# A change to a kernel

A Trainium2 kernel in raw Bass. Each change is traced through the code before it is run; then its result is given, and at the end why.

## The inputs

The reference program's inputs, by name, type and shape:

~~~text
x: float32 [4, 512, 128]
ctx_1024: float32 [4, 154, 128]
mask_BxS2_ff1: float32 [4, 154]
mask_Bx1xSxS2_ff0: float32 [4, 1, 512, 154]
L0_xattn_wq: float32 [128, 128]
L0_xattn_wk: float32 [128, 128]
L0_xattn_wv: float32 [128, 128]
L0_xattn_wo: float32 [128, 128]
L0_xattn_bo: float32 [128]
L0_xattn_ln_gamma: float32 [128]
L0_xattn_ln_beta: float32 [128]
L1_xattn_sa_wq: float32 [128, 128]
L1_xattn_sa_bq: float32 [128]
L1_xattn_sa_wk: float32 [128, 128]
L1_xattn_sa_bk: float32 [128]
L1_xattn_sa_wv: float32 [128, 128]
L1_xattn_sa_bv: float32 [128]
L1_xattn_sa_wo: float32 [128, 128]
L1_xattn_sa_bo: float32 [128]
L1_xattn_ca_wq: float32 [128, 128]
L1_xattn_ca_bq: float32 [128]
L1_xattn_ca_wk: float32 [128, 128]
L1_xattn_ca_bk: float32 [128]
L1_xattn_ca_wv: float32 [128, 128]
L1_xattn_ca_bv: float32 [128]
L1_xattn_ca_wo: float32 [128, 128]
L1_xattn_ca_bo: float32 [128]
L1_xattn_ln1_g: float32 [128]
L1_xattn_ln1_b: float32 [128]
L1_xattn_ln2_g: float32 [128]
L1_xattn_ln2_b: float32 [128]
L1_xattn_ln3_g: float32 [128]
L1_xattn_ln3_b: float32 [128]
L1_xattn_router_w: float32 [128, 8]
L1_xattn_router_b: float32 [8]
L1_xattn_e_w1: float32 [8, 128, 512]
L1_xattn_e_b1: float32 [8, 512]
L1_xattn_e_w2: float32 [8, 512, 128]
L1_xattn_e_b2: float32 [8, 128]
L2_xattn_ln1_g: float32 [128]
L2_xattn_ln1_b: float32 [128]
L2_xattn_ln2_g: float32 [128]
L2_xattn_ln2_b: float32 [128]
L2_xattn_ln3_g: float32 [128]
L2_xattn_ln3_b: float32 [128]
L2_xattn_a1_wq: float32 [128, 128]
L2_xattn_a1_wk: float32 [128, 128]
L2_xattn_a1_wv: float32 [128, 128]
L2_xattn_a1_wo: float32 [128, 128]
L2_xattn_a1_bo: float32 [128]
L2_xattn_a2_wq: float32 [128, 128]
L2_xattn_a2_wk: float32 [128, 128]
L2_xattn_a2_wv: float32 [128, 128]
L2_xattn_a2_wo: float32 [128, 128]
L2_xattn_a2_bo: float32 [128]
L2_xattn_ff_w1: float32 [128, 1024]
L2_xattn_ff_b1: float32 [1024]
L2_xattn_ff_w2: float32 [512, 128]
L2_xattn_ff_b2: float32 [128]
L2_xattn_d_q1: float32 [1]
L2_xattn_d_k1: float32 [1]
L2_xattn_d_v1: float32 [1]
L2_xattn_d_w1: float32 [1]
L2_xattn_d_q2: float32 [1]
L2_xattn_d_k2: float32 [1]
L2_xattn_d_v2: float32 [1]
L2_xattn_d_w2: float32 [1]
L3_xattn_ln1_w: float32 [128]
L3_xattn_ln2_w: float32 [128]
L3_xattn_Wq: float32 [128, 1024]
L3_xattn_Wk: float32 [128, 256]
L3_xattn_Wv: float32 [128, 256]
L3_xattn_Wo: float32 [1024, 128]
L3_xattn_Wgate: float32 [128, 512]
L3_xattn_Wup: float32 [128, 512]
L3_xattn_Wdown: float32 [512, 128]
~~~

## The kernel

This version passes the check below. Parts that the changes do not touch are left out, as marked.

~~~python
import concourse.bass as bass
import numpy as np
from concourse import mybir
from contextlib import ExitStack
B, TOKENS, CTX, D = 4, 512, 154, 128
P = 128
HEADS, HD = 16, 8
TILES = TOKENS // P
CTX_TAIL = CTX - P
GQ_HEADS, KV_HEADS, GQ_HD = 16, 4, 64
EXPERTS, FF = 8, 512
CH = FF // P
ROUND = 1.5 * 2.0 ** 23
HALF_ROUND = 1024.0
LOWEST = -1.0e30
STEPS = HEADS * 2
# ... lines 17 to 22 stand in the diff
        "L2_xattn_ln3_g", "L2_xattn_ln3_b", "L3_xattn_ln1_w", "L3_xattn_ln2_w"]
ROWS = ["L1_xattn_sa_bv", "L1_xattn_ca_bv",
        "L0_xattn_bo", "L1_xattn_sa_bo", "L1_xattn_ca_bo", "L2_xattn_a1_bo", "L2_xattn_a2_bo", "L2_xattn_ff_b2",
# ... lines 26 to 31 left out
class Attention:
    def __init__(self, index, name, cross, bias=False, masked=False, quant=0, causal=False, grouped=False):
        self.index, self.name, self.cross, self.bias, self.masked = index, name, cross, bias, masked
        self.quant, self.causal, self.grouped = quant, causal, grouped
        self.hT = (1, 2, 3, 5, 6, 8)[index]
        self.quant_base = (index - 3) * STEPS
        self.exact = index < 3
# ... lines 39 to 44 stand in the diff
        self.per_group = len(self.steps) // GROUPS
    def keys(self, p):
        return CTX if self.cross else (2 * P * (p + 1) if self.causal else TOKENS)
    def key_tiles(self, p):
# ... lines 49 to 56 stand in the diff
            if self.cross:
                out.append((g, [[(j, 0, 0, 0)] for j in range(4)] + [[(None, 1, 0, 0)]]))
# ... lines 59 to 65 left out
STACK = len(Q_TERMS) * HD
ATTNS = [Attention(0, "L0", cross=True, masked=True),
# ... lines 68 to 73 left out
UNITS = {i: [(g, b, pieces) for b, (g, units) in enumerate(z) for pieces in units] for i, z in BATCHES.items()}
UNIT_BASE, BATCH_BASE = {}, {}
units_so_far = batches_so_far = steps_so_far = 0
for a in ATTNS:
    a.base = steps_so_far
    steps_so_far += len(a.steps)
    if a.exact:
# ... lines 81 to 83 left out
KEY_BANKS = [(0, 1, 2), (3, 4, 5), (6, 7)]
ALL_STACKS = [len(KEY_BANKS) + PAIRS if a.cross else 2 * PAIRS for a in ATTNS[:3]]
STACK_BASE = [sum(ALL_STACKS[:i]) for i in range(3)]
# ... lines 87 to 97 stand in the diff
    return number, copied
CHUNK, COPIED = count_chunks()
# ... lines 100 to 105 left out
def build(nc, io, out):
    fp32, bf16, fp16, u32 = mybir.dt.float32, mybir.dt.bfloat16, mybir.dt.float16, mybir.dt.uint32
    ALU, ACT, AX = mybir.AluOpType, mybir.ActivationFunctionType, mybir.AxisListType
    ctx = ExitStack()
    with ctx:
        def sb(name, shape, dt=fp32):
            return ctx.enter_context(nc.sbuf_tensor(name, shape, dt))
        def sem(name):
            return ctx.enter_context(nc.semaphore(name))
        ident = sb("ident", [P, P])
        ident_half = sb("ident_half", [P, P], fp16)
# ... lines 117 to 128 left out
        out_scale = sb("out_scale", [P, 2])
# ... lines 130 to 170 left out
        gq_qT = sb("gq_qT", [P, GQ_HEADS // 2, TOKENS])
        gq_o = sb("gq_o", [P, TILES, GQ_HEADS * GQ_HD])
        place = gq_qT[:, :, :].rearrange("p a b -> p (a b)").bitcast(bf16)
# ... lines 174 to 180 left out
        select = {side: sb(f"{side}_select", [P, 3, HEADS, STACK], bf16) for side in "qk"}
# ... lines 182 to 184 left out
        gq_v = sb("gq_v", [P, 2, KV_HEADS * GQ_HD])
        top_rows = gq_v[:, :, :].rearrange("p a b -> p (a b)").bitcast(bf16).rearrange("p (a q) -> p a q", a=2)
# ... lines 187 to 189 left out
        pad_rows = sb("pad_rows", [P, CTX], bf16)
        pad_terms = sb("pad_terms", [P, 3, CTX], bf16)
# ... lines 192 to 197 stand in the diff
        vf = sb("vf", [P, TILES, D])
        o = sb("o", [P, TILES, D])
        acc_sb = [z[:, :, :].rearrange("p a b -> p (a b)") for z in (vf, o)]
        pad_col = sb("pad_col", [P, 2])
        pad_col_add = sb("pad_col_add", [P, 2])
        codes = sb("codes", [P, 2, 2, TOKENS], fp16)
        place = codes[:, :, :, :].rearrange("p a b q -> p (a b q)").bitcast(fp32)
        shifted = place[:, 0:4 * CTX].rearrange("p (a b k) -> p a b k", a=2, b=2)
        turn = place.rearrange("p (a q) -> p a q", a=2)
# ... lines 207 to 216 stand in the diff
        total = sb("total", [P, TILES * HEADS])
        inv_total = sb("inv_total", [P, TILES * HEADS])
        oT = sb("oT", [P, TOKENS])
        gq_oT = gq_qT
        gq_kT = sb("gq_kT", [P, 2, KV_HEADS, CTX])
        ff_h = gq_qT[:, :, :].rearrange("p (a c) q -> p a c q", a=2)
# ... lines 223 to 233 left out
        score = [ctx.enter_context(nc.psum_tensor(f"score{i}", [P, 2, 512], fp32)) for i in range(2)]
        trans = [ctx.enter_context(nc.psum_tensor(f"trans{i}", [P, 512], fp32)) for i in range(2)]
        acc = ctx.enter_context(nc.psum_tensor("acc", [P, 512], fp32))
        misc = ctx.enter_context(nc.psum_tensor("misc", [P, 512], fp32))
# ... lines 238 to 268 left out
        q_ready = sem("q_ready")
        k_ready = sem("k_ready")
# ... lines 271 to 273 left out
        probs_ready = sem("probs_ready")
        inv_ready = sem("inv_ready")
        top_found = sem("top_found")
        codes_ready = sem("codes_ready")
        chunk_raised = sem("chunk_raised")
# ... lines 279 to 285 stand in the diff
        summed = sem("summed")
        parts_ready = sem("parts_ready")
# ... lines 288 to 305 left out
        gq_q_ready = sem("gq_q_ready")
# ... lines 307 to 337 left out
        def load_sequence(sp, one, arrived):
            col_dram = io["mask_BxS2_ff1"][one, :].rearrange("a k -> k a")
            for dst, src in [(x[:, :, :], x_dram[one, :, :, :].rearrange("a p t d -> p (a t) d")),
# ... lines 341 to 347 left out
                sp.dma_start(dst, src).then_inc(arrived, 16)
        with nc.Block() as once:
# ... lines 350 to 364 left out
            def _(act):
                act.wait_ge(weights_in, 16 * len(loads))
                for dst, src in late_loads:
                    act.dma_start(whole(dst), src).then_inc(late_weights_in, 16)
# ... lines 369 to 379 left out
            def _(sp):
                for dst, src in loads:
                    sp.dma_start(dst if isinstance(dst, bass.AP) else whole(dst), src).then_inc(weights_in, 16)
# ... lines 383 to 386 left out
            def _(pool):
# ... lines 388 to 390 left out
                nc.gpsimd.memset(gq_kT[:, :, :, :], 0.0)
                nc.gpsimd.memset(ctxT_tail4[:, :, :], 0.0)
# ... lines 393 to 398 stand in the diff
                nc.gpsimd.memset(v_cols[:, :, :, :], 0.0).then_inc(cleared, 1)
                nc.gpsimd.memset(v_tail[:, :, :], 0.0).then_inc(cleared, 1)
# ... lines 401 to 403 left out
                for i in range(2):
                    nc.gpsimd.memset(wide[:, :, i, :, 16 + HD * i:16 + HD * (i + 1)], 1.0)
            @once.vector
            def _(dve):
# ... lines 408 to 418 left out
                for j in range(4):
                    rows_j = slice(32 * j, 32 * j + CTX_TAIL)
                    for i in range(2):
                        at = i * (P + HD) + 32 * j + 16
# ... lines 423 to 439 left out
        def copy_chunk(copy, s, c, tiles):
            full = [k for k, m in tiles if m == P]
            if full:
                ins = copy(pT[:, s % 2, full[0]:full[-1] + 1, :],
                           trans[c % 2][:, 0:2 * P * len(full)].rearrange("p (k q) -> p k q", q=2 * P))
            if len(full) < len(tiles):
                at = 2 * P * len(full)
                ins = copy(pT[0:CTX_TAIL, s % 2, tiles[-1][0], :], trans[c % 2][0:CTX_TAIL, at:at + 2 * P])
            return ins
        with nc.Fori(0, B) as b:
          with nc.Block() as block:
# ... lines 451 to 460 left out
            def _(pe):
                def raise_tiles(src):
                    for t in range(TILES):
                        ins = nc.tensor.transpose(misc[:, t * P:(t + 1) * P], src[:, t, :], ident[:, :])
                    return ins
# ... lines 466 to 484 left out
                def project_values(a):
# ... lines 486 to 491 left out
                    else:
                        bank = acc if a.exact else trans[1]
# ... lines 494 to 535 left out
                def scores_exact(a, i):
# ... lines 537 to 553 left out
                    for s in range(2):
                        h = 2 * c + s
                        bank = score[i % 2][:, s, :]
# ... lines 557 to 571 left out
                def scores(a, i):
                    p, h = a.steps[i]
                    if i >= 2:
                        pe.wait_ge(top_ready if a.masked else probs_ready,
                                   (a.base if a.masked else a.quant_base) + i - 1)
                    for j in range(2):
                        t = 2 * p + j
                        n = a.keys(p)
                        dst = one_bank(i, j) if a.grouped else score[i % 2][:, j, 0:n]
                        if a.grouped:
                            q, k = gq_qT[:, h // 2, :], gq_kT[:, h % 2, h // (GQ_HEADS // KV_HEADS), :]
                        else:
                            r = 32 * (h // 4)
                            q, k = qT_codes[r:r + 32, :], k4_codes[r:r + 32, h % 4, :]
                        ins = nc.tensor.matmul(dst, q[:, t * P:(t + 1) * P], k[:, 0:n], start=True, stop=True)
                    ins.then_inc(scores_ready, 1)
# ... lines 588 to 599 left out
                def scores_transposed(a, u):
                    g, b, pieces = UNITS[a.index][u]
                    at = UNIT_BASE[a.index] + u
                    if u == 0:
                        pe.wait_ge(stacked["act"], ACT_STACK_BASE[a.index] + (len(KEY_BANKS) + 2 if a.cross else 6))
                    if u >= 2:
                        pe.wait_ge(expT_ready, at - 1)
                    if u == 0 or UNITS[a.index][u - 1][0] != g:
                        pe.wait_ge(top_rows_ready, GROUPS * a.index + g + 1)
                    bank = trans[u % 2]
# ... lines 610 to 629 left out
                def weigh_batch(a, b):
# ... lines 631 to 634 left out
                    if b == 0:
                        pe.wait_ge(v_spread, sum(6 if z.cross else 2 * TILES for z in ATTNS[:a.index + 1]))
# ... lines 637 to 640 left out
                    for n, ((j, k, q0, c0), src) in enumerate(sorted(pieces, key=lambda z: z[0][1])):
                        src = src[:, c0:c0 + TOKENS - q0]
                        if j is None:
                            at = g % 2 * P
# ... lines 645 to 657 left out
                def attend_exact(a):
                    own = not a.cross
# ... lines 660 to 673 left out
                    per = len(UNITS[a.index]) // GROUPS
                    b = 0
                    for g in range(GROUPS):
                        sent = 0
                        for n in range(per):
# ... lines 679 to 691 left out
                            if n == per - 2 and g + 1 < GROUPS:
                                raise_tops(a, g + 1)
                    pe.wait_ge(top_ready, a.base + len(a.steps))
                    raise_norm(a, 0)
                    while b < len(BATCHES[a.index]):
                        weigh_batch(a, b)
                        b += 1
# ... lines 699 to 708 stand in the diff
                            pe.wait_ge(chunk_copied[who], n)
# ... lines 710 to 747 stand in the diff
                                                  gq_o[:, 2 * p + j, c * P:(c + 1) * P], ident[:, :])
                    ins.then_inc(oT_raised, 1)
                    if k:
# ... lines 751 to 785 stand in the diff
                        ins = nc.tensor.matmul(acc_t[:, t, :], oT[:, t * P:(t + 1) * P], attn_w[a.index][:, 3, :],
                                               start=True, stop=True)
                    ins.then_inc(wo_ready, 1)
                def ups(w, c, bank):
                    return nc.tensor.matmul(bank, w[:, c * P:(c + 1) * P], hT[:, :], start=True, stop=True)
                def downs(bank, h, w):
                    for t in range(TILES):
                        for c in range(CH):
                            ins = nc.tensor.matmul(bank[:, t * D:(t + 1) * D], h[:, c, t * P:(t + 1) * P], w[:, c, :],
                                                   start=(c == 0), stop=(c == CH - 1))
                    return ins
                def experts():
# ... lines 798 to 809 left out
                    def down(e):
# ... lines 811 to 813 left out
                        downs(trans[e % 2], ff_h[:, e % 2, :, :], e_w2[:, e, :, :]).then_inc(down_raised, 1)
                    up(0)
                    for e in range(EXPERTS):
# ... lines 817 to 830 left out
                        if e == 5:
                            pe.wait_ge(ctx_normed, 1)
                            raise_context(ctx_n, misc).then_inc(ctxT_raised, 1)
                        down(e)
                def feed_forward(n, w_g, w_u, w_d):
# ... lines 836 to 843 left out
                    downs(trans[0], ff_h[:, 0, :, :], w_d).then_inc(ff_down_raised, 1)
                def grouped_project_context():
                    pe.wait_ge(ctx_nT_ready, 1)
                    for g in range(KV_HEADS):
                        at = slice((g % 2) * CTX, (g % 2 + 1) * CTX)
# ... lines 849 to 857 left out
                def grouped_project():
                    pe.wait_ge(hT_ready, 8)
                    pe.wait_ge(k_ready, 3)
                    for c in range(GQ_HEADS // 2):
# ... lines 862 to 865 left out
                        at = slice(c * P, (c + 1) * P)
# ... lines 867 to 869 left out
                raise_context(ctx_in, trans[0]).then_inc(ctxT_raised, 1)
                raise_tiles(x).then_inc(normedT_raised, 1)
                pe.wait_ge(ctxT_ready, 1)
                for a in ATTNS[:3]:
# ... lines 874 to 876 left out
                    attend_exact(a)
# ... lines 878 to 880 left out
                raise_normed(5)
                own, cross = ATTNS[3:5]
# ... lines 883 to 895 stand in the diff
                feed_forward(0, ff_w1[:, FF:], ff_w1[:, 0:FF], ff_w2)
                grouped_project_context()
                raise_normed(8)
                grouped_project()
                attend(ATTNS[5])
                grouped_wo(GQ_HEADS - 1)
# ... lines 902 to 905 left out
            def _(act):
# ... lines 907 to 932 left out
                def copy_key_bank(a, n):
                    act.wait_ge(select_raised, STACK_BASE[a.index] + n + 1)
                    of, pairs = KEY_BANKS[n], len(KEY_BANKS[n])
                    src = up_bank[n][:, 0:pairs * CTX].rearrange("p (c k) -> p c k", k=CTX)
# ... lines 937 to 945 left out
                def copy_stack(a, n):
                    c = n // 2
                    act.wait_ge(select_raised, STACK_BASE[a.index] + n + 1)
                    bank = up_bank[n] if n < 4 else trans[n % 2] if n < 8 else misc
# ... lines 950 to 956 left out
                def attend_exact(a):
                    units = UNITS[a.index]
                    per = len(units) // GROUPS
                    half = len(BATCHES[a.index]) // 2
                    def copy_acc(x):
                        act.wait_ge(weighed, BATCH_BASE[a.index] + half * (x + 1))
                        nc.scalar.copy(acc_sb[x], acc[:, :]).then_inc(acc_copied, 1)
# ... lines 964 to 968 left out
                    for u, (g, b, pieces) in enumerate(units):
# ... lines 970 to 977 left out
                        nc.scalar.activation(expT[u % SLOTS], trans[u % 2][:, :], ACT.Exp, bias=bias)\
# ... lines 979 to 982 left out
                            copy_query_stack(a, 4 + 2 * g + n)
                        if g + 1 < GROUPS and n == per - 2:
# ... lines 985 to 991 stand in the diff
                            act.wait_ge(top_ready, a.base + i + 1)
                            if i >= 2:
                                if a.quant:
                                    act.wait_ge(codes_ready, a.quant_base + i - 1)
                                else:
                                    act.wait_ge(chunk_raised, CHUNK[a.index, i - 2][-1] + 1)
                            for j in range(2):
                                at = (2 * p + j) * HEADS + h
                                src = shifted[:, i % 2, j, :] if a.masked else score[i % 2][:, j, 0:n]
                                ins = nc.scalar.activation(
                                    probs[:, i % 2, j, 0:n], src, ACT.Exp, bias=minus_top[:, at:at + 1],
# ... lines 1003 to 1009 stand in the diff
                                who, _ = COPIED[c]
# ... lines 1011 to 1021 stand in the diff
                    act.wait_ge(shifted_logits, 1)
                    nc.scalar.activation(route[:, :, :], logits[:, :, :], ACT.Exp).then_inc(route_exp, 1)
                    act.wait_ge(gap_ready, 1)
                    nc.scalar.activation(r2[:, :], r1[:, :], ACT.Exp).then_inc(gap_exp, 1)
                    for e in range(EXPERTS):
# ... lines 1027 to 1033 left out
                        if e == 3:
                            act.wait_ge(combineT_raised, 1)
                            nc.scalar.copy(combineT[:, :], misc[0:EXPERTS, :]).then_inc(combineT_ready, 1)
                        if e == 6:
                            act.wait_ge(ctxT_raised, 2)
                            nc.scalar.activation(ctx_nT[:, :], misc[:, 0:CTX], ACT.Copy, scale=col("L3_xattn_ln1_w"))\
                                .then_inc(ctx_nT_ready, 1)
                def gates(n, func):
                    for c in range(CH):
                        act.wait_ge(gate_raised, n * CH + c + 1)
                        if c >= 2:
                            act.wait_ge(ff_h_ready, n * CH + c - 1)
# ... lines 1046 to 1054 stand in the diff
                nc.scalar.copy(ctxT[:, :], trans[0][:, 0:CTX]).then_inc(ctxT_ready, 1)
                features(1)
                for a in ATTNS[:3]:
# ... lines 1058 to 1070 left out
                    attend_exact(a)
                    features(a.index + 2)
                up_experts()
# ... lines 1074 to 1080 stand in the diff
                nc.scalar.copy(gq_v[:, 0, :], trans[1][:, 0:KV_HEADS * GQ_HD])
                nc.scalar.copy(gq_v[0:CTX_TAIL, 1, :], trans[1][0:CTX_TAIL, KV_HEADS * GQ_HD:]).then_inc(v_ready, 1)
                features(8)
                attend(ATTNS[5])
# ... lines 1085 to 1087 left out
            def _(dve):
# ... lines 1089 to 1117 left out
                def spread_values(a, dst, src, i, j=None):
# ... lines 1119 to 1122 left out
                    if a.bias:
                        name = ("L1_xattn_sa_bv", "L1_xattn_ca_bv")[a.index - 1]
                        ins = nc.vector.tensor_tensor(dst, heads(src), heads(rows[r, ROWS.index(name), :]), ALU.add)
                    else:
                        ins = nc.vector.tensor_copy(dst, heads(src))
                    ins.then_inc(v_spread, 1)
                def rounded(a, dst, src, size, m=P):
                    s = 4 * (a.quant - 1) + size
                    then(nc.vector.tensor_scalar(dst, src, inv_sizes[0:m, s:s + 1], ROUND,
                                                 ALU.mult, ALU.add))
                    then(nc.vector.tensor_scalar(dst, dst, ROUND - 128.0, ROUND + 127.0, ALU.max, ALU.min))
                def value_codes(a):
                    dve.wait_ge(v_raised, a.index + 1)
# ... lines 1136 to 1142 stand in the diff
                    if a.quant:
                        for side in ("kq" if a.cross else "qk"):
                            dve.wait_ge(k_raised if side == "k" else q_raised, a.index + 1)
                            if side == "q":
                                rounded(a, qT[:, :], misc[:, :], 0)
                                nc.vector.tensor_scalar(qT_codes[:, :], qT[:, :], -ROUND, None, ALU.add)\
                                    .then_inc(q_ready, 1)
                            else:
                                rounded(a, kf[:, 0:n], trans[0][:, 0:n], 1)
# ... lines 1152 to 1154 left out
                                ins.then_inc(k_ready, 1)
                        return
                    def split(side, n):
                        src, p3 = {"q": qT, "k": kf}[side], parts[side]
# ... lines 1159 to 1172 left out
                    for c in range(2):
                        n = STACK_BASE[a.index] + (len(KEY_BANKS) + c + 1 if a.cross else 2 * c + 2)
                        bank = (up_bank[3], trans[0])[c] if a.cross else up_bank[2 * c + 1]
                        dve.wait_ge(select_raised, n)
                        nc.vector.tensor_copy(q_stack[:, c, :], bank[:, :]).then_inc(stacked["dve"], 1)
# ... lines 1178 to 1188 left out
                def split_tops(a, g):
                    tops = minus_top[:, :].rearrange("p (t h) -> p t h", h=HEADS)[:, :, 4 * g:4 * g + 4]
                    to = top_cols[:, g % 2, :, :, :]
# ... lines 1192 to 1199 left out
                def attend_exact(a):
# ... lines 1201 to 1209 left out
                    for t in range(TILES + 1):
                        if t < TILES:
                            at = slice(t * P, (t + 1) * P)
                            nc.vector.reciprocal(inv_sum[:, at], score[0][:, 1, at]).then_inc(dve_order, 1)
                        if t:
                            at = slice((t - 1) * P, t * P)
# ... lines 1216 to 1218 left out
                def top_exact(a, i):
# ... lines 1220 to 1222 left out
                    if a.cross:
                        dst = tops[:, :, 2 * n:2 * n + 2]
                        src = score[i % 2][:, :, 0:2 * CTX].rearrange("p s (j k) -> p s j k", j=2)
                    else:
                        dst, src = tops[:, :, n], score[i % 2][:, :, 0:P * (n + 1)]
                    nc.vector.tensor_reduce(dst, src, axis=AX.X, op=ALU.max, negate=True).then_inc(top_ready, 1)
                def top(a, i):
                    p, h = a.steps[i]
                    n = a.keys(p)
                    two = slice(2 * p, 2 * p + 2)
                    dst = minus_top[:, :].rearrange("p (t h) -> p t h", h=HEADS)[:, two, h]
                    raw = top_score[:, :].rearrange("p (t h) -> p t h", h=HEADS)[:, two, h]
                    dve.wait_ge(scores_ready, a.base + i + 1)
                    if a.grouped:
                        if i >= 2:
                            dve.wait_ge(probs_ready, a.quant_base + i - 1)
                        for j in range(2):
                            t = 2 * p + j
                            ins = nc.vector.tensor_tensor_reduce(
                                out=shifted[:, i % 2, j, :], in0=one_bank(i, j), in1=mask_add[:, t, :], scale=1.0,
                                scalar=-3.0e38, op0=ALU.add, op1=ALU.max,
                                accum_out=top_score[:, t * HEADS + h:t * HEADS + h + 1])
                        then(ins)
                        nc.vector.tensor_scalar(dst, raw, -1.0, None, ALU.mult).then_inc(top_ready, 1)
                    else:
                        nc.vector.tensor_reduce(raw, score[i % 2][:, :, 0:n], axis=AX.X, op=ALU.max, negate=True)\
                            .then_inc(top_found, 1)
                def invert(a, i):
                    p, h = a.steps[i]
                    two = slice(2 * p, 2 * p + 2)
                    t, v_ = (z[:, :].rearrange("p (t h) -> p t h", h=HEADS)[:, two, h] for z in (total, inv_total))
                    dve.wait_ge(probs_ready, a.quant_base + i + 1)
                    if a.cross:
                        then(nc.vector.tensor_scalar(t, t, sizes[:, 7:8], None, ALU.mult))
                    nc.vector.reciprocal(v_, t).then_inc(inv_ready, 1)
# ... lines 1258 to 1264 stand in the diff
                    for j in range(2):
                        at = (2 * p + j) * HEADS + h
# ... lines 1267 to 1280 stand in the diff
                            for c, tiles in zip(CHUNK[a.index, s], a.chunks(p)):
                                if COPIED[c][0] != "dve":
# ... lines 1283 to 1313 stand in the diff
                        dve.wait_ge(out_written, (b + 1) * 16)
                    dst = x if 4 <= n <= 7 else y
# ... lines 1316 to 1322 stand in the diff
                    then(add_up(a.index + 1, acc_t))
                    norm(a.index + 1, y)
                dve.wait_ge(logits_raised, 1)
                then(nc.vector.tensor_tensor(logits[:, :, :],
                                             misc[:, 0:TILES * EXPERTS].rearrange("p (t e) -> p t e", t=TILES),
                                             router_b[:, :].unsqueeze(1).to_broadcast([P, TILES, EXPERTS]), ALU.add))
# ... lines 1329 to 1363 left out
                nc.vector.tensor_scalar(spread[:, 0:2], spread[:, 0:2], 1e-6, None, ALU.add).then_inc(ctx_stats, 1)
# ... lines 1365 to 1385 left out
                nc.vector.tensor_tensor(x[:, :, :], x[:, :, :], row_all(POST_BIAS[3]), ALU.add).then_inc(x_ready, 1)
# ... lines 1387 to 1425 left out
                ins.then_inc(k_ready, 1)
                for c in range(GQ_HEADS // 2):
                    dve.wait_ge(gq_q_raised, c + 1)
                    if c >= 2:
                        dve.wait_ge(gq_q_ready, c - 1)
                    elif c == 0:
                        dve.wait_ge(k_ready, 3)
# ... lines 1433 to 1443 left out
            def _(pool):
# ... lines 1445 to 1464 left out
                def quantise(a):
# ... lines 1466 to 1468 left out
                    def scale_top(i):
                        pool.wait_ge(top_found, a.quant_base + i + 1)
                        nc.gpsimd.tensor_scalar(heads(minus_top, i), heads(top_score, i),
                                                exp_scale[:, a.quant - 1:a.quant], None, ALU.mult).then_inc(top_ready, 1)
                    scale_top(0)
                    for i in range(STEPS):
                        p, h = a.steps[i]
                        n = a.keys(p)
                        if i + 1 < STEPS:
                            scale_top(i + 1)
                        pool.wait_ge(inv_ready, a.quant_base + i + 1)
                        if not a.cross:
# ... lines 1481 to 1487 stand in the diff
                                                          inv_total[:, at:at + 1], HALF_ROUND, ALU.mult, ALU.add)
                        ins.then_inc(codes_ready, 1)
                def pads():
                    nc.gpsimd.tensor_scalar(pad_col_add[:, :], pad_col[:, :], -1.0, 1.0e10, ALU.add, ALU.mult)
                    then(nc.gpsimd.tensor_scalar(pad_add[:, :], pad_rep[:, :], -1.0, 1.0e10, ALU.add, ALU.mult))
# ... lines 1493 to 1502 left out
                def tails(a):
                    pool.wait_ge(stacked["act"], ACT_STACK_BASE[a.index] + len(KEY_BANKS))
                    two = k_half_ctx[:, :, :].rearrange("p (g z s) k -> p g z s k", z=2, s=2)
                    for s in range(2):
                        r = slice(s * STACK, (s + 1) * STACK)
                        for z in range(2):
                            at = z * P + 64 * z + 32 * s
# ... lines 1510 to 1545 left out
                for c in range(GQ_HEADS // 2):
                    pool.wait_ge(gq_q_turned, c + 1)
                    nc.gpsimd.tensor_tensor(gq_qT[:, c, :], gq_qT[:, c, :], turn[:, c % 2, :], ALU.add)\
                        .then_inc(gq_q_ready, 1)
# ... lines 1550 to 1558 left out
def constants():
# ... lines 1560 to 1566 left out
    for n in range(2):
        for i in range(2):
            for j in range(4):
                for d in range(HD):
                    at = (4 * (2 * n + i) + j) * HD + d
# ... lines 1572 to 1600 left out
~~~

## The check

Each version is built for the chip and then run in the instruction-level simulator with its race detector on. The run must end, and the outputs must be finite and agree with the reference within bounds. A version can fail by a data race, a semaphore race, a deadlock, NaN or inf, wrong values, a read of memory that it has not written, or a refusal by the build. The simulator fills memory that was never written with NaN and refuses most reads of bytes that still belong to an earlier tile.

## Change 1, to the kernel above

~~~diff
--- before.py
+++ after.py
@@ -17,6 +17,8 @@
 GROUPS = HEADS // 4
 PAIRS = HEADS // 2
 SLOTS = 12
+CODE_SLOTS = 8
+QUADS = STEPS // 4
 COLS = ["L1_xattn_sa_bq", "L1_xattn_sa_bk", "L1_xattn_ca_bq", "L1_xattn_ca_bk",
         "L0_xattn_ln_gamma", "L0_xattn_ln_beta", "L1_xattn_ln1_g", "L1_xattn_ln1_b", "L1_xattn_ln2_g",
         "L1_xattn_ln2_b", "L2_xattn_ln1_g", "L2_xattn_ln1_b", "L2_xattn_ln2_g", "L2_xattn_ln2_b",
@@ -39,6 +41,8 @@
         self.lag = 3 if quant else 2
         if self.exact:
             self.steps = [(c, n) for c in range(PAIRS) for n in range(2 if cross else TILES)]
+        elif quant:
+            self.steps = [(p, 4 * j + i) for p in range(2) for i in range(4) for j in range(4)]
         else:
             self.steps = [(p, h) for p in range(2) for h in range(HEADS)]
         self.base = 0
@@ -49,8 +53,8 @@
         n = self.keys(p)
         return [(k, min(P, n - k * P)) for k in range((n + P - 1) // P)]
     def chunks(self, p):
-        t, per = self.key_tiles(p), (4 if self.quant else 2)
-        return [t[i:i + per] for i in range(0, len(t), per)]
+        t = self.key_tiles(p)
+        return [t[i:i + 2] for i in range(0, len(t), 2)]
     def batches(self):
         out = []
         for g in range(GROUPS):
@@ -87,11 +91,11 @@
 ACT_STACK_BASE = [sum(ALL_STACKS[:i]) - 2 * i for i in range(3)]
 def count_chunks():
     number, copied, n, by = {}, [], 0, {"act": 0, "dve": 0}
-    for a in ATTNS[3:]:
+    for a in ATTNS[5:]:
         for i, (p, _) in enumerate(a.steps):
             number[a.index, i] = list(range(n, n + len(a.chunks(p))))
             for _ in a.chunks(p):
-                who = "act" if n % 2 and not a.quant else "dve"
+                who = "act" if n % 2 else "dve"
                 by[who] += 1
                 copied.append((who, by[who]))
                 n += 1
@@ -192,6 +196,8 @@
         pad_left = sb("pad_left", [P, CTX])
         v_cols = sb("v_cols", [P, TILES, HEADS, 32])
         v_tail = sb("v_tail", [P, 2, 2 * (P + HD)])
+        v_quant = sb("v_quant", [P, TILES, HEADS, 32], bf16)
+        v_quant_tail = sb("v_quant_tail", [P, HEADS, 32], bf16)
         ctxT_tail4 = sb("ctxT_tail4", [P, 4, 32])
         probs = sb("probs", [P, 2, 2, TOKENS])
         qT, kf = probs[:, 1, 0, :], probs[:, 1, 1, :]
@@ -207,10 +213,9 @@
         expT = [gq_o[:, n // 2, n % 2 * TOKENS:(n % 2 + 1) * TOKENS] for n in range(8)] +\
             [probs[:, 0, 0, :], probs[:, 0, 1, :], turn[:, 0, :], turn[:, 1, :]]
         pT = k4_codes[:, :, :].rearrange("p a b -> p (a b)").bitcast(fp32).rearrange("p (a b q) -> p a b q", a=2, b=2)
-        place = gq_o[:, 2:4, :].rearrange("p a b -> p (a b)").bitcast(bf16)
-        pT_codes = place[:, 0:4 * TOKENS].rearrange("p (a b q) -> p a b q", a=2, b=TILES)
-        qT_codes = place[:, 4 * TOKENS:5 * TOKENS]
-        v_codes = place[:, 5 * TOKENS:6 * TOKENS].rearrange("p (t d) -> p t d", d=D)
+        pT_codes = gq_o[:, :, :].rearrange("p a b -> p (a b)").bitcast(bf16)\
+            .rearrange("p (a b q) -> p a b q", a=CODE_SLOTS, b=TILES)
+        qT_codes = gq_qT[:, :, :].rearrange("p a b -> p (a b)").bitcast(bf16)[:, 0:TOKENS]
         ff_g = gq_o[:, 2, :].rearrange("p (a q) -> p a q", a=2)
         top_score = sb("top_score", [P, TILES * HEADS])
         minus_top = sb("minus_top", [P, TILES * HEADS])
@@ -279,7 +284,10 @@
         chunk_copied = {"act": sem("chunk_copied_act"), "dve": sem("chunk_copied_dve")}
         pv_ready = sem("pv_ready")
         o_step_ready = sem("o_step_ready")
-        o_ready = sem("o_ready")
+        codes_raised = sem("codes_raised")
+        codes_copied = sem("codes_copied")
+        quad_weighed = sem("quad_weighed")
+        oT_scaled = sem("oT_scaled")
         oT_raised = sem("oT_raised")
         oT_ready = sem("oT_ready")
         wo_ready = sem("wo_ready")
@@ -393,6 +401,8 @@
                 nc.gpsimd.memset(k_half[:, :, :].rearrange("p h k -> p (h k)").bitcast(fp32), 0.0)
                 nc.gpsimd.memset(k_half_ctx[:, :, :].rearrange("p h k -> p (h k)").bitcast(fp32), 0.0)
                 nc.gpsimd.memset(k_tail[:, :, :], 0.0)
+                nc.gpsimd.memset(v_quant[:, :, :, :], 0.0)
+                nc.gpsimd.memset(v_quant_tail[:, :, :], 0.0)
                 nc.gpsimd.memset(top_cols[:, :, :, :, :], 0.0)
                 nc.gpsimd.memset(pad_rows[:, :], 0.0)
                 nc.gpsimd.memset(ones_pad[:, :], 0.0)
@@ -699,10 +709,7 @@
                     raise_norm(a, 1)
                 def transposes(a, i):
                     p, h = a.steps[i]
-                    if a.quant:
-                        pe.wait_ge(codes_ready, a.quant_base + i + 1)
-                    else:
-                        pe.wait_ge(probs_ready, a.quant_base + i + 1)
+                    pe.wait_ge(probs_ready, a.quant_base + i + 1)
                     for c, tiles in zip(CHUNK[a.index, i], a.chunks(p)):
                         if c >= 2:
                             who, n = COPIED[c - 2]
@@ -710,38 +717,30 @@
                         for slot, (k, m) in enumerate(tiles):
                             for j in range(2):
                                 at = slice((2 * slot + j) * P, (2 * slot + j + 1) * P)
-                                if a.quant:
-                                    ins = nc.tensor.transpose(trans[c % 2][:, :].bitcast(fp16)[0:m, at],
-                                                              codes[:, i % 2, j, k * P:k * P + m], ident_half[:, :])
-                                else:
-                                    ins = nc.tensor.transpose(trans[c % 2][0:m, at],
-                                                              probs[:, i % 2, j, k * P:k * P + m], ident[:, :])
+                                ins = nc.tensor.transpose(trans[c % 2][0:m, at],
+                                                          probs[:, i % 2, j, k * P:k * P + m], ident[:, :])
                         ins.then_inc(chunk_raised, 1)
                 def weigh(a, i):
                     p, h = a.steps[i]
                     for c in CHUNK[a.index, i]:
                         who, n = COPIED[c]
                         pe.wait_ge(chunk_copied[who], n)
-                    if a.grouped and i >= 2:
+                    if i >= 2:
                         pe.wait_ge(o_step_ready, i - 1)
                     tiles = a.key_tiles(p)
                     for j in range(2):
                         for k, m in tiles:
-                            src = (pT_codes if a.quant else pT)[0:m, i % 2, k, j * P:(j + 1) * P]
-                            if a.grouped:
-                                g = h // (GQ_HEADS // KV_HEADS)
-                                dst = (misc if i % 2 else acc)[:, j * GQ_HD:(j + 1) * GQ_HD]
-                                vals = gq_v[0:m, k, g * GQ_HD:(g + 1) * GQ_HD]
-                            else:
-                                dst = acc[:, (2 * p + j) * D + h * HD:(2 * p + j) * D + (h + 1) * HD]
-                                vals = v_codes[0:m, k, h * HD:(h + 1) * HD]
+                            src = pT[0:m, i % 2, k, j * P:(j + 1) * P]
+                            g = h // (GQ_HEADS // KV_HEADS)
+                            dst = (misc if i % 2 else acc)[:, j * GQ_HD:(j + 1) * GQ_HD]
+                            vals = gq_v[0:m, k, g * GQ_HD:(g + 1) * GQ_HD]
                             ins = nc.tensor.matmul(dst, src, vals, start=(k == 0), stop=(k == tiles[-1][0]))
                     ins.then_inc(pv_ready, 1)
                 def grouped_out(s):
                     k = s // 2
                     pe.wait_ge(o_step_ready, s + 1)
                     if k:
-                        pe.wait_ge(oT_ready, 2 + k)
+                        pe.wait_ge(oT_ready, k)
                     p, c = k // 8, k % 8
                     for j in range(2):
                         ins = nc.tensor.transpose(out_bank[:, j * P:(j + 1) * P],
@@ -751,35 +750,64 @@
                         grouped_wo(k - 1)
                 def grouped_wo(k):
                     p, c = k // 8, k % 8
-                    pe.wait_ge(oT_ready, 2 + k + 1)
+                    pe.wait_ge(oT_ready, k + 1)
                     for j in range(2):
                         ins = nc.tensor.matmul(wo_bank[:, (2 * p + j) * D:(2 * p + j + 1) * D],
                                                gq_oT[:, c, (2 * p + j) * P:(2 * p + j + 1) * P], gq_wo[:, c, :],
                                                start=(k == 0 and j == 0), stop=(k == GQ_HEADS - 1 and j == 1))
                     if k == GQ_HEADS - 1:
                         ins.then_inc(wo_ready, 1)
-                def attend(a):
-                    if a.grouped:
-                        pe.wait_ge(gq_q_ready, GQ_HEADS // 2)
-                    else:
-                        pe.wait_ge(q_ready, a.index - 2)
+                def raise_codes(a, i):
+                    p, h = a.steps[i]
+                    n = a.quant_base + i
+                    pe.wait_ge(codes_ready, n + 1)
+                    if i >= 2:
+                        pe.wait_ge(codes_copied, n - 1)
+                    for k in range(len(a.key_tiles(p))):
+                        for j in range(2):
+                            at = slice((2 * k + j) * P, (2 * k + j + 1) * P)
+                            ins = nc.tensor.transpose(trans[n % 2][:, :].bitcast(fp16)[:, at],
+                                                      codes[:, i % 2, j, k * P:(k + 1) * P], ident_half[:, :])
+                    ins.then_inc(codes_raised, 1)
+                def weigh_quad(a, n):
+                    p, i = n // 4, n % 4
+                    pe.wait_ge(codes_copied, a.quant_base + 4 * n + 4)
+                    tiles = len(a.key_tiles(p))
+                    for k in range(tiles):
+                        vals = v_quant_tail if a.cross and k else v_quant[:, k, :, :]
+                        for j in range(4):
+                            ins = nc.tensor.matmul(acc[32 * j:32 * j + 32, 2 * P * p:2 * P * (p + 1)],
+                                                   vals[:, 4 * j + i, :],
+                                                   pT_codes[:, (4 * n + j) % CODE_SLOTS, k, :],
+                                                   start=(i == 0 and k == 0), stop=(i == 3 and k == tiles - 1))
+                    ins.then_inc(quad_weighed, 1)
+                def attend_quant(a):
+                    pe.wait_ge(q_ready, a.index - 2)
                     pe.wait_ge(k_ready, a.index - 2)
-                    for i in range(STEPS + a.lag + (4 if a.grouped else 1)):
+                    for i in range(STEPS + a.lag + 1):
                         if i < STEPS:
                             scores(a, i)
-                        if i == a.lag and a.quant:
+                        if i == a.lag:
                             pe.wait_ge(v_ready, a.index - 2)
+                        if 0 <= i - a.lag < STEPS:
+                            raise_codes(a, i - a.lag)
+                        if i > a.lag and (i - a.lag) % 4 == 0:
+                            weigh_quad(a, (i - a.lag) // 4 - 1)
+                def attend(a):
+                    pe.wait_ge(gq_q_ready, GQ_HEADS // 2)
+                    pe.wait_ge(k_ready, a.index - 2)
+                    for i in range(STEPS + a.lag + 4):
+                        if i < STEPS:
+                            scores(a, i)
                         if 0 <= i - a.lag < STEPS:
                             transposes(a, i - a.lag)
                         if a.lag < i <= STEPS + a.lag:
                             weigh(a, i - a.lag - 1)
-                        if a.grouped and i >= a.lag + 4 and (i - a.lag) % 2:
+                        if i >= a.lag + 4 and (i - a.lag) % 2:
                             grouped_out(i - a.lag - 4)
                 def project_out(a):
                     if not a.exact:
-                        pe.wait_ge(o_ready, a.index - 2)
-                        raise_tiles(o).then_inc(oT_raised, 1)
-                        pe.wait_ge(oT_ready, a.index - 2)
+                        pe.wait_ge(oT_scaled, a.index - 2)
                     for t in range(TILES):
                         if a.exact:
                             pe.wait_ge(oT_tile_ready, TILES * a.index + t + 1)
@@ -883,13 +911,13 @@
                 project_queries(own)
                 project_keys(own)
                 project_values(own)
-                attend(own)
+                attend_quant(own)
                 project_out(own)
                 project_keys(cross)
                 project_values(cross)
                 raise_normed(6)
                 project_queries(cross)
-                attend(cross)
+                attend_quant(cross)
                 project_out(cross)
                 raise_normed(7)
                 pe.wait_ge(hT_ready, 7)
@@ -985,7 +1013,7 @@
                             copy_tops(g + 1)
                     copy_acc(1)
                 def attend(a):
-                    for i in range(STEPS + a.lag + (4 if a.grouped else 0)):
+                    for i in range(STEPS + a.lag + 4 if a.grouped else STEPS):
                         if i < STEPS:
                             p, h = a.steps[i]
                             n = a.keys(p)
@@ -1003,7 +1031,7 @@
                                     scale=exp_scale[:, a.quant - 1:a.quant] if a.quant else 1.0,
                                     accum_out=total[:, at:at + 1])
                             ins.then_inc(probs_ready, 1)
-                        if 0 <= i - a.lag < STEPS:
+                        if a.grouped and 0 <= i - a.lag < STEPS:
                             s = i - a.lag
                             p, h = a.steps[s]
                             for c, tiles in zip(CHUNK[a.index, s], a.chunks(p)):
@@ -1011,11 +1039,11 @@
                                 if who == "act":
                                     act.wait_ge(chunk_raised, c + 1)
                                     if s >= 2:
-                                        act.wait_ge(pv_ready, a.quant_base + s - 1)
+                                        act.wait_ge(pv_ready, s - 1)
                                     copy_chunk(nc.scalar.copy, s, c, tiles).then_inc(chunk_copied["act"], 1)
                         if a.grouped and i >= a.lag + 4 and (i - a.lag) % 2:
                             k = (i - a.lag - 4) // 2
-                            act.wait_ge(oT_raised, 2 + k + 1)
+                            act.wait_ge(oT_raised, k + 1)
                             nc.scalar.copy(gq_oT[:, k % 8, k // 8 * 2 * P:(k // 8 + 1) * 2 * P],
                                            out_bank[:, 0:2 * P]).then_inc(oT_ready, 1)
                 def up_experts():
@@ -1046,9 +1074,6 @@
                         bias = ffb_cols[:, CH + c:CH + c + 1] if n == 0 else 0.0
                         nc.scalar.activation(ff_g[:, c % 2, :], score[0][:, c % 2, :], func, bias=bias)\
                             .then_inc(gate_ready, 1)
-                def outputs(a):
-                    act.wait_ge(oT_raised, a.index - 2)
-                    nc.scalar.copy(oT[:, :], misc[:, :]).then_inc(oT_ready, 1)
                 act.wait_ge(ctxT_raised, 1)
                 nc.scalar.copy(ctxT_tail4[:, :, 0:CTX_TAIL],
                                trans[0][:, P:CTX].unsqueeze(1).to_broadcast([P, 4, CTX_TAIL]))
@@ -1074,7 +1099,6 @@
                 features(5)
                 for a in ATTNS[3:5]:
                     attend(a)
-                    outputs(a)
                     features(a.index + 3)
                 gates(0, ACT.Gelu)
                 act.wait_ge(v_raised, 6)
@@ -1136,7 +1160,14 @@
                     for k, m in ([(0, P), (1, CTX_TAIL)] if a.cross else [(slice(0, TILES), P)]):
                         bank = trans[1][:, :].rearrange("p (t d) -> p t d", t=TILES)[0:m, k, :]
                         rounded(a, vf[0:m, k, :], bank, 2, m)
-                        ins = nc.vector.tensor_scalar(v_codes[0:m, k, :], vf[0:m, k, :], -ROUND, None, ALU.add)
+                        for i in range(4):
+                            if a.cross:
+                                to = (v_quant_tail[0:m, :, :] if k else v_quant[:, 0, :, :]).rearrange("p (j i) c -> p j i c", i=4)[:, :, i, :]
+                                of = vf[0:m, k, :].rearrange("p (j i d) -> p j i d", i=4, d=HD)[:, :, i, :]
+                            else:
+                                to = v_quant[:, :, :, :].rearrange("p t (j i) c -> p (t j) i c", i=4)[:, :, i, :]
+                                of = vf[:, :, :].rearrange("p t (j i d) -> p (t j) i d", i=4, d=HD)[:, :, i, :]
+                            ins = nc.vector.tensor_scalar(to[:, :, HD * i:HD * (i + 1)], of, -ROUND, None, ALU.add)
                     ins.then_inc(v_ready, 1)
                 def project(a):
                     n = CTX if a.cross else TOKENS
@@ -1258,7 +1289,7 @@
                 def grouped_step(a, i):
                     p, h = a.steps[i]
                     two = slice(2 * p, 2 * p + 2)
-                    dve.wait_ge(pv_ready, a.quant_base + i + 1)
+                    dve.wait_ge(pv_ready, i + 1)
                     t, v_ = (z[:, :].rearrange("p (t h) -> p t h", h=HEADS)[:, two, h] for z in (total, inv_total))
                     then(nc.vector.reciprocal(v_, t))
                     bank = (misc if i % 2 else acc)[:, 0:2 * GQ_HD].rearrange("p (j d) -> p j d", j=2)
@@ -1267,14 +1298,31 @@
                         ins = nc.vector.tensor_scalar(gq_o[:, 2 * p + j, h * GQ_HD:(h + 1) * GQ_HD], bank[:, j, :],
                                                       inv_total[:, at:at + 1], None, ALU.mult)
                     ins.then_inc(o_step_ready, 1)
+                def attend_quant(a):
+                    for i in range(STEPS + a.lag):
+                        if i < STEPS:
+                            top(a, i)
+                        if i == 1:
+                            value_codes(a)
+                        if 1 <= i < STEPS + 1:
+                            invert(a, i - 1)
+                        if i >= a.lag:
+                            copy_codes(a, i - a.lag)
+                    dve.wait_ge(quad_weighed, QUADS * (a.index - 2))
+                    nc.vector.tensor_scalar(oT[:, :], acc[:, :], out_scale[:, a.quant - 1:a.quant], None, ALU.mult)\
+                        .then_inc(oT_scaled, 1)
+                def copy_codes(a, s):
+                    n, tiles = a.quant_base + s, len(a.key_tiles(0))
+                    dve.wait_ge(codes_raised, n + 1)
+                    if s >= CODE_SLOTS:
+                        dve.wait_ge(quad_weighed, QUADS * (a.index - 3) + (s - CODE_SLOTS) // 4 + 1)
+                    nc.vector.tensor_scalar(pT_codes[:, s % CODE_SLOTS, 0:tiles, :].rearrange("p k q -> p (k q)"),
+                                            trans[n % 2][:, :].bitcast(fp16)[:, 0:2 * P * tiles],
+                                            -HALF_ROUND, 255.0, ALU.add, ALU.min).then_inc(codes_copied, 1)
                 def attend(a):
                     for i in range(STEPS + a.lag + 2):
                         if i < STEPS:
                             top(a, i)
-                        if i == 1 and a.quant:
-                            value_codes(a)
-                        if a.quant and 1 <= i < STEPS + 1:
-                            invert(a, i - 1)
                         if 0 <= i - a.lag < STEPS:
                             s = i - a.lag
                             p, h = a.steps[s]
@@ -1283,31 +1331,10 @@
                                     continue
                                 dve.wait_ge(chunk_raised, c + 1)
                                 if s >= 2:
-                                    dve.wait_ge(pv_ready, a.quant_base + s - 1)
-                                if a.quant:
-                                    ins = copy_codes(s, c, tiles)
-                                else:
-                                    ins = copy_chunk(nc.vector.tensor_copy, s, c, tiles)
-                                ins.then_inc(chunk_copied["dve"], 1)
-                        if a.grouped and i >= a.lag + 2:
+                                    dve.wait_ge(pv_ready, s - 1)
+                                copy_chunk(nc.vector.tensor_copy, s, c, tiles).then_inc(chunk_copied["dve"], 1)
+                        if i >= a.lag + 2:
                             grouped_step(a, i - a.lag - 2)
-                    if not a.grouped:
-                        dve.wait_ge(pv_ready, a.quant_base + STEPS)
-                        ins = nc.vector.tensor_scalar(o[:, :, :].rearrange("p t d -> p (t d)"), acc[:, :],
-                                                      out_scale[:, a.quant - 1:a.quant], None, ALU.mult)
-                        ins.then_inc(o_ready, 1)
-                def copy_codes(s, c, tiles):
-                    bank = trans[c % 2][:, :].bitcast(fp16)
-                    full = [k for k, m in tiles if m == P]
-                    ins = nc.vector.tensor_scalar(pT_codes[:, s % 2, full[0]:full[-1] + 1, :],
-                                                  bank[:, 0:2 * P * len(full)].rearrange("p (k q) -> p k q", q=2 * P),
-                                                  -HALF_ROUND, 255.0, ALU.add, ALU.min)
-                    if len(full) < len(tiles):
-                        at = 2 * P * len(full)
-                        ins = nc.vector.tensor_scalar(pT_codes[0:CTX_TAIL, s % 2, tiles[-1][0], :],
-                                                      bank[0:CTX_TAIL, at:at + 2 * P], -HALF_ROUND, 255.0,
-                                                      ALU.add, ALU.min)
-                    return ins
                 def add_up(n, src):
                     dve.wait_ge(resid_ready, n)
                     if n == 1:
@@ -1316,7 +1343,7 @@
                     return nc.vector.tensor_tensor(dst[:, :, :], src, resid[:, :, :], ALU.add)
                 def sublayer(a):
                     project(a)
-                    (attend_exact if a.exact else attend)(a)
+                    (attend_exact if a.exact else attend_quant)(a)
                     dve.wait_ge(wo_ready, a.index + 1)
                 for a in ATTNS[:3]:
                     sublayer(a)
@@ -1481,7 +1508,7 @@
                             then(nc.gpsimd.tensor_scalar(heads(inv_total, i), heads(inv_total, i),
                                                          inv_sizes[:, 3:4], None, ALU.mult))
                         if i >= 2:
-                            pool.wait_ge(chunk_raised, CHUNK[a.index, i - 2][-1] + 1)
+                            pool.wait_ge(codes_raised, a.quant_base + i - 1)
                         for j in range(2):
                             at = (2 * p + j) * HEADS + h
                             ins = nc.gpsimd.tensor_scalar(codes[:, i % 2, j, 0:n], probs[:, i % 2, j, 0:n],
~~~

### Trace

1. The hunks in order.
- Constants: `CODE_SLOTS = 8`, `QUADS = STEPS // 4` = 8.
- `steps` for quant becomes `(p, 4 * j + i)`; `chunks` always takes two tiles; `count_chunks` covers only `ATTNS[5:]`.
- New SBUF `v_quant` (4096 B per partition) and `v_quant_tail` (1024 B). `pT_codes` now fills all of `gq_o`, `qT_codes` moves into `gq_qT`, and `v_codes` goes.
- Semaphores: `o_ready` out; `codes_raised`, `codes_copied`, `quad_weighed`, `oT_scaled` in.
- Pool: two memsets in `once`.
- PE: `transposes`, `weigh`, `attend` become grouped-only; new `raise_codes`, `weigh_quad`, `attend_quant`; `project_out` waits `oT_scaled`; the `oT_ready` offsets drop by 2.
- ACT: loop bounds, grouped guard, `pv_ready` and `oT_raised` offsets, `outputs` removed.
- DVE: `value_codes` scatters by head; `attend_quant`, `copy_codes`; `attend` grouped-only; `sublayer` calls the new form.
- Pool `quantise` waits `codes_raised`.

2. Steps and quads. Step index is 16p + 4i + j, head 4j + i. `weigh_quad` has `p, i = n // 4, n % 4`, slot `(4 * n + j) % CODE_SLOTS`. For n=0: steps 0..3, heads 0,4,8,12, slots 0..3. For n=5: p=1, i=1, steps 20..23, heads 1,5,9,13, slots 4..7. For n=7: steps 28..31, slots 4..7. All agree. `scores` takes `h` from `steps`, so q and k follow.

3. Do the values land on the right partitions? Head 4j+i sits in columns `HD * i:HD * (i + 1)` of its 32. Output is `acc[32 * j:32 * j + 32, ...]`, so row 32j+8i+d = 8(4j+i)+d, the feature index. The other columns are zero from the memset and are never written later. Columns 256p + 128j' + q are token tile 2p+j'. Hence `acc` is already the transposed output, and `oT` is its scaled copy: what `project_out` uses as stationary.

4. Shapes in `value_codes`. Own: `v_quant` as `p (t j) i c`: t stride 512 = 4 × 128, so the merge is legal; slice [128,16,8]. `vf` as `p (t j) i d`: strides 128 = 4 × 32; slice [128,16,8]. Cross k=1: [26,4,8] on both sides. Cross k=0: [128,4,8]. These match. The values are integers between -128 and 127, exact in bf16.

5. The accumulation bits. `start=(i == 0 and k == 0)` for each j clears bank × quadrant j only, because 32 output rows are one quadrant. The four groups lie in different quadrants, which the Trainium skill's PSUM page calls independent. At n=4 (p=1) the start clears bits of columns 0..255 too, but the p=0 group ended at n=3 and the data stay. No partial sum is lost. The four column tiles share a bank on disjoint partitions with all rows, which that page allows; the hazard it names is different row tiles.

6. The new step order changes the row group (`r = 32 * (h // 4)`) on every score step. Could two row tiles meet in one bank? Steps i and i+1 use `score[i % 2]`, different tensors and banks, and i+2 waits `probs_ready` of step i. No.

7. Cross tail. `raise_codes` transposes `codes[:, i % 2, j, k * P:(k + 1) * P]`, columns 128..255, though cross writes only 0:154. Are columns 154..255 unwritten or NaN? Own attention has `keys` = 512 and wrote all 512 columns of both slots and both j. `shifted` is a grouped use and `turn` serves exact and grouped work; in the printed lines neither is written between own and cross. So the bytes are finite codes near 1024. The copy then puts finite numbers on rows 26..127 of tile 1, and `v_quant_tail` has zeros there: `value_codes` writes only `[0:m]` with m=26. Products are 0. Ordering to Pool's older writes comes with `codes_ready`, from the same engine in order.

8. Sizes. `gq_o` is 4096 fp32 = 8192 bf16 = 8 × 4 × 256. A trans bank is 1024 fp16; own uses 2·128·4 = 1024, cross 512. The copy `p k q -> p (k q)` is contiguous from k=0. Fp16 into fp16 is the transpose's form; DVE reads PSUM and writes SBUF. All legal. The growth of 5 KiB cannot be weighed: most allocations are left out.

9. Waits on PE and DVE, own, lag 3. PE i=3: `v_ready` 1, then `raise_codes(0)` into `trans[0]`, waiting `codes_ready` 1. `trans[0]` held keys, read before `k_ready`; `trans[1]` held values, read before `v_ready`. Both close. PE i=5: step 2 waits `codes_copied` 1. PE i=7: `raise_codes(4)` waits 3 copies, `weigh_quad(0)` waits 4. DVE copies step 3 at its i=6, needing `codes_raised` 4, issued by PE at i=6. DVE i=11: step 8 overwrites slot 0 and waits `quad_weighed` 1, issued by PE at i=7. DVE s=12 waits 2, given at PE i=11. Last: PE i=35 weighs quad 7 with 32 copies; the DVE loop ends at i=34 with s=31, then waits 8. No cycle.

10. Cross: thresholds 32+..., `QUADS * (a.index - 3)` = 8 for slots, final wait 16. Slots 0..7 are reused without a wait for s<8, but DVE has already waited for own's eight quads. `v_quant` is rewritten after the same wait. Pool's `codes_raised, a.quant_base + i - 1` covers step i-2 in its slot. For i<2 in cross, the `inv_ready` chain lies behind own's end.

11. `acc` and `oT`. DVE reads `acc`, then `oT_scaled`; only then does PE write `acc_t` and later `trans[0]` for cross keys. Cross's first quad follows cross's `q_ready`, behind DVE's `add_up` and norm in DVE order. `oT` is overwritten in cross after 16 quads, which PE completes after own's output projection. Ordered.

12. Aliases. `qT_codes` lies in the first 1 KiB of `gq_qT`, shared with `ff_h` and with views in left-out lines. The experts' downs precede own's query projection on PE, and `q_raised` gates the DVE write; the feed-forward comes after cross. `gq_o` serves `expT`, `ff_g` and grouped output, outside this span as printed. Other aliases may be in left-out lines.

13. Removed counts. `chunk_raised`, `chunk_copied`, `pv_ready`, `oT_raised` and `oT_ready` now start in grouped work: `s - 1`, `i + 1`, `k + 1`, `c + 1` fit increments from 0. Chunks c=0,1 wait for no copy, but `probs_ready` 65 comes after ACT's copies out of `trans[1]`, and `trans[0]`'s last reader precedes `hT_ready` 8. ACT's quant loop shrinks to `STEPS`; it copied nothing there before, because quant chunks were all "dve". ACT loses the `oT_raised` wait with the copy it guarded.

14. The memsets of the new buffers have no increment. DVE's first write lies in the blocks of the `Fori` after `once`, so the block boundary separates them. How semaphores are cleared per iteration is left out; no printed hunk edits a list naming `o_ready`, which fits a generic clear.

15. Weighing: no fault followed to a failure. The riskiest access is the read of `codes` columns 154..255 in cross, closed by own's full 512-column write and the zero rows of `v_quant_tail`. Remaining doubt is in space and unseen aliases. The forecast is a pass.

Verdict before the run: it passes the check (chance of passing: 83 in 100).

### Result

The version passed the check. It also gave the right result on a Trainium2 chip.

## Why change 1 passed

A near version produced NaN or inf:

~~~text
NonfiniteError: trans0 has 83 nan elements, 0.12664794921875%
~~~

From that version to this one (the hunks that bear on the fault; one other is left out):

~~~diff
--- before.py
+++ after.py
@@ -402,4 +403,5 @@
                 nc.gpsimd.memset(k_tail[:, :, :], 0.0)
                 nc.gpsimd.memset(v_quant[:, :, :, :], 0.0)
+                nc.gpsimd.memset(v_quant_tail[:, :, :], 0.0)
                 nc.gpsimd.memset(top_cols[:, :, :, :, :], 0.0)
                 nc.gpsimd.memset(pad_rows[:, :], 0.0)
@@ -762,20 +764,21 @@
                     if i >= 2:
                         pe.wait_ge(codes_copied, n - 1)
-                    for k, m in a.key_tiles(p):
+                    for k in range(len(a.key_tiles(p))):
                         for j in range(2):
                             at = slice((2 * k + j) * P, (2 * k + j + 1) * P)
-                            ins = nc.tensor.transpose(trans[n % 2][:, :].bitcast(fp16)[0:m, at],
-                                                      codes[:, i % 2, j, k * P:k * P + m], ident_half[:, :])
+                            ins = nc.tensor.transpose(trans[n % 2][:, :].bitcast(fp16)[:, at],
+                                                      codes[:, i % 2, j, k * P:(k + 1) * P], ident_half[:, :])
                     ins.then_inc(codes_raised, 1)
                 def weigh_quad(a, n):
                     p, i = n // 4, n % 4
                     pe.wait_ge(codes_copied, a.quant_base + 4 * n + 4)
-                    tiles = a.key_tiles(p)
-                    for k, m in tiles:
+                    tiles = len(a.key_tiles(p))
+                    for k in range(tiles):
+                        vals = v_quant_tail if a.cross and k else v_quant[:, k, :, :]
                         for j in range(4):
                             ins = nc.tensor.matmul(acc[32 * j:32 * j + 32, 2 * P * p:2 * P * (p + 1)],
-                                                   v_quant[0:m, k, 4 * j + i, :],
-                                                   pT_codes[0:m, (4 * n + j) % CODE_SLOTS, k, :],
-                                                   start=(i == 0 and k == 0), stop=(i == 3 and k == tiles[-1][0]))
+                                                   vals[:, 4 * j + i, :],
+                                                   pT_codes[:, (4 * n + j) % CODE_SLOTS, k, :],
+                                                   start=(i == 0 and k == 0), stop=(i == 3 and k == tiles - 1))
                     ins.then_inc(quad_weighed, 1)
                 def attend_quant(a):
@@ -1160,5 +1163,5 @@
                         for i in range(4):
                             if a.cross:
-                                to = v_quant[0:m, k, :, :].rearrange("p (j i) c -> p j i c", i=4)[:, :, i, :]
+                                to = (v_quant_tail[0:m, :, :] if k else v_quant[:, 0, :, :]).rearrange("p (j i) c -> p j i c", i=4)[:, :, i, :]
                                 of = vf[0:m, k, :].rearrange("p (j i d) -> p j i d", i=4, d=HD)[:, :, i, :]
                             else:
~~~

The weakest place is the cross layer's 26-row second key tile. `copy_codes` reads `trans[n % 2]` on all 128 partitions over two tiles. The version therefore transposes `k * P:(k + 1) * P`, so rows 26..127 are freshly written. Their source, columns 154..255 of `codes`, still holds finite codes of the own layer.

The near version transposed `[0:m, at]` with m = 26, leaving rows 26..127 of that tile stale. In `trans[0]` those fp32 columns 128..153 are the cross keys, read by the copy as fp16. The count fits: 102 rows × 26 columns give 2652 low halves, and about 1 in 32 of random fp16 patterns is NaN, which gives 83. The message's 83 over 65536 fp16 elements is 0.1266 percent. The message names the bank; `rounded(a, kf[:, 0:n], trans[0][:, 0:n], 1)` shows that the cross keys lie there, and the count, not the message, ties the NaN to them.

Contracting all 128 rows then needs zero values beside those codes. `v_quant[:, 1]` keeps own values in rows 26..127, so `v_quant_tail`, zeroed once and written only in `[0:m]`, replaces it. The deciding rule comes from code and message: every element a VectorE float read covers must hold a finite value in the format of the read.

The trace in hindsight. Step 7 decided it: it followed the full-width transpose to `codes` columns 154..255 and closed the extra rows with the zeros of `v_quant_tail`. It did not say what the full transpose prevents, stale fp32 keys in `trans[0]` read as fp16, nor why tile 1 of `v_quant` would not serve. Its own-layer `keys` of 512 rests on the left-out list of layers. Step 8 could not add up the space and step 12 left unseen aliases open; the pass and the right result on the chip settle both for this run.

To carry over. When a copy is widened to whole tiles, check that the producer writes every row the copy reads in the same format, and that the rows beyond the real data meet zeros in the contraction.
